# A change to a kernel

A Trainium2 kernel in raw Bass. Each change is traced through the code before it is run; then its result is given, and at the end why.

## The inputs

From the reference program:

~~~python
kernel_name = 'mk_decoder_postln_d1_seqx_r4_7a6ce6'
~~~

The reference program's inputs, by name, type and shape:

~~~text
x: float32 [4, 512, 256]
ctx_1024: float32 [4, 512, 256]
L0_attn_Wq: float32 [256, 256]
L0_attn_bq: float32 [256]
L0_attn_Wk: float32 [256, 256]
L0_attn_bk: float32 [256]
L0_attn_Wv: float32 [256, 256]
L0_attn_bv: float32 [256]
L0_attn_Wo: float32 [256, 256]
L0_attn_bo: float32 [256]
L0_xattn_Wq: float32 [256, 256]
L0_xattn_bq: float32 [256]
L0_xattn_Wk: float32 [256, 256]
L0_xattn_bk: float32 [256]
L0_xattn_Wv: float32 [256, 256]
L0_xattn_bv: float32 [256]
L0_xattn_Wo: float32 [256, 256]
L0_xattn_bo: float32 [256]
L0_ffn_gate_w: float32 [256, 8]
L0_ffn_gate_b: float32 [8]
L0_ffn_w1: float32 [8, 256, 1024]
L0_ffn_b1: float32 [8, 1024]
L0_ffn_w2: float32 [8, 1024, 256]
L0_ffn_b2: float32 [8, 256]
L0_ffn_ws1: float32 [256, 1024]
L0_ffn_bs1: float32 [1024]
L0_ffn_ws2: float32 [1024, 256]
L0_ffn_bs2: float32 [256]
~~~

## The kernel

This version passes the check below. Parts that the changes do not touch are left out, as marked.

~~~python
from contextlib import ExitStack
import concourse.bass as bass
from concourse import mybir
F = mybir.dt.float32
FR = mybir.dt.float32r
I32 = mybir.dt.int32
ACT = mybir.ActivationFunctionType
ALU = mybir.AluOpType
AX = mybir.AxisListType.X
P = 128
B, S, D = 4, 512, 256
T = B * S
NT = S // P
KD = D // P
# ... lines 15 to 28 left out
CT = 2 * P
CHUNKS = T // CT
# ... lines 31 to 36 stand in the diff
PAIRS = HALF // 2
STACK_DMAS = 3 + 2 * 3
def side_blocks(i):
    return [n for n in (i - 1, i + 1) if 0 <= n < NT]
def build(nc, x_d, xT_d, cT_d, w_d, brow_d, bcol_d, gate_w_d, gate_b_d,
          w1_d, b1T_d, w2_d, b2_d, ws1_d, bs1T_d, ws2_d, bs2_d, out_d):
    ctx = ExitStack()
    with ctx:
# ... lines 45 to 52 left out
        X = sb("X", [P, B * NT, D])
# ... lines 54 to 56 left out
        brow = sb("brow", [P, 3, D])
# ... lines 58 to 60 left out
        stats = sb("stats", [P, NT, 6])
        mv = sb("mv", [P, NT, 2])
        rstd = sb("rstd", [P, NT])
# ... lines 64 to 74 left out
        c_s = sb("c_s", [P, 2, KD, S], FR, att)
# ... lines 76 to 83 left out
        c_raw = sb("c_raw", [P, KD, S], F, att)
        v_wait = c_raw[:, :, :].rearrange("p k t -> p (k t)").rearrange("p (n d) -> p n d", n=NT)
        res = sb("res", [P, 2, NT, D], F, att)
# ... lines 87 to 135 left out
        R = {n: sb("r_" + n, [P, B * NT, E], F, mo) for n in
             ("t0", "oh1", "oh2", "lg2", "mask", "c0", "c1", "pos")}
# ... lines 138 to 156 left out
        sb("kept", [P, EW], F, fin)
# ... lines 158 to 161 left out
        fo = sb("fo", [P, B, NT, D], F, fin)
        fin.close()
# ... lines 164 to 170 stand in the diff
          g_ps g_out lg_ps lg_out lgT_ps lgT_out
          ws_in we_in eb_in r_step r_exp r_exp_in r_ps table_ready slots_ready
# ... lines 173 to 175 left out
          """.split()
# ... lines 177 to 182 left out
        def mm3(pe, out, lhs, rhs, first=True, last=True, check=False):
            for n, (a, b) in enumerate(PARTS):
# ... lines 185 to 188 left out
        def _(sp):
# ... lines 190 to 193 left out
            sp.dma_start(brow[:, :, :], brow_d.partition_broadcast(P)).then_inc(s["b_in"], 16)
# ... lines 195 to 198 left out
            for b in range(B):
                sp.dma_start(X[:, NT * b:NT * b + NT, :],
                             x_d[b * S:(b + 1) * S, :].rearrange("(n p) d -> p n d", p=P)).then_inc(s["x_in"], 16)
            sp.dma_start(c_raw[:, :, :], cT_d[:, 0:S].rearrange("(k p) t -> p k t", p=P)).then_inc(s["c_raw_in"], 16)
            sp.wait_ge(s["pad_set"], 4)
            sp.dma_start(slot_rows[:, 0:D].rearrange("(i p) d -> p i d", p=P),
                         attn[:, 0:1, :].broadcast_to([P, TILES, D])).then_inc(s["pad_out"], 16)
            sp.dma_start(slot_rows[:, D:].rearrange("(i p) d -> p i d", p=P), pad_end[:, :, :]).then_inc(s["pad_out"], 16)
            def rows_away(b, h):
                sp.wait_ge(s["qk2_lo"], 4 * b + 2 * h + 1)
                sp.dma_start(k_rows[h].rearrange("l p t -> p l t"), k_s[:, h, :, :].bitcast(F)).then_inc(k_away[h], 16)
                sp.wait_ge(s["qk2_lo"], 4 * b + 2 * h + 2)
# ... lines 211 to 228 left out
            def body(b, first, last):
# ... lines 230 to 247 left out
                if not last:
                    sp.wait_ge(s["v_set"], b + 1)
                    sp.dma_start(c_raw[:, :, :], cT_d[:, bass.ts(nb, S)].rearrange("(k p) t -> p k t", p=P))\
                        .then_inc(s["c_raw_in"], 16)
# ... lines 252 to 255 left out
            sp.wait_ge(s["w1_ps"], 2 * B)
# ... lines 257 to 261 left out
            sp.wait_ge(s["lgT_out"], B)
            sp.wait_ge(s["x_kept"], 2 * B)
# ... lines 264 to 281 left out
            def rows_ahead(i, q):
                t = 2 * i + q
                sp.wait_ge(s["xT_ps"], t + 1)
                sp.dma_start(xs[:, q, :], slot_rows[bass.ts(t + 2, P), 0:D]).then_inc(xs_in[q], 16)
# ... lines 286 to 309 left out
        def _(pool):
            def split(dst, src, free, hi, lo, n):
                for sem_, value in free:
                    pool.wait_ge(s[sem_], value)
                nc.gpsimd.tensor_tensor(dst[:, 0, :, :], src[:, :, :], zero[:, :, :].broadcast_to([P, KD, S]), ALU.add)\
                    .then_inc(s[hi], 1)
                pool.wait_ge(s[hi], n + 1)
                nc.gpsimd.tensor_tensor(dst[:, 1, :, :], src[:, :, :], dst[:, 0, :, :].bitcast(F), ALU.subtract)\
                    .then_inc(s[lo], 1)
            nc.gpsimd.memset(zero[:, :, :], 0.0).then_inc(s["zeroed"], 1)
            pool.wait_ge(s["zeroed"], 1)
# ... lines 321 to 340 left out
            for i in range(4):
                pool.wait_ge(s["wsplit_hi"], i + 1)
                nc.gpsimd.tensor_tensor(W_s[1][:, i, 1, :, :], raw2[:, i, :, :],
                                        W_s[1][:, i, 0, :, :].bitcast(F), ALU.subtract).then_inc(s["wsplit"], 1)
# ... lines 345 to 347 left out
            for b in range(B):
                Xb = X[:, NT * b:NT * b + NT, :]
                nc.gpsimd.tensor_tensor(Xb, Xb, brow[:, 0:1, :].broadcast_to([P, NT, D]), ALU.add)\
# ... lines 351 to 356 left out
            nc.gpsimd.memset(v_aug[:, :, :, DH:DH + 1], 1.0).then_inc(s["masks"], 1)
# ... lines 358 to 371 stand in the diff
                if not first:
                    pool.wait_ge(s["pv_done"], 8 * 2 * b)
                pool.wait_ge(s["v2_out"], 2 * b + 2)
                nc.gpsimd.tensor_tensor(v_aug[:, :, :, 0:DH], v_wait.rearrange("p n (h d) -> p n h d", d=DH),
# ... lines 376 to 398 stand in the diff
            nc.gpsimd.memset(ones[:, :], 1.0).then_inc(s["consts2"], 1)
# ... lines 400 to 418 left out
            nc.gpsimd.tensor_tensor(ws_s[:, 1, KD * HID:], ws[:, KD * HID:], ws_s[:, 0, KD * HID:].bitcast(F),
                                    ALU.subtract).then_inc(s["ws2_lo"], 1)
# ... lines 421 to 423 left out
            def scatter(v, q, first):
# ... lines 425 to 427 left out
                nc.gpsimd.tensor_copy(stage[:, q, :, 0:D], X[:, bass.ds(t, 1), :].broadcast_to([P, 2, D]))
# ... lines 429 to 445 left out
            for b in range(B):
                Xb = X[:, NT * b:NT * b + NT, :]
                nc.gpsimd.tensor_tensor(Xb, Xb, shared_y[:, NT * b:NT * b + NT, :], ALU.add).then_inc(s["x_sum"], 1)
            pool.wait_ge(s["meta_in"], 16)
            def rows_out(t, q):
                pool.wait_ge(s["y_out"], t + 1)
                nc.gpsimd.tensor_copy(yidx[:, q, :], meta[:, bass.ds(t, 1), 0]).then_inc(s["y_idx"], 1)
# ... lines 453 to 462 left out
            for b in range(B):
                if b + 1 < B:
                    y = yl[:, b + 1, :, 0, :]
                    pool.wait_ge(yl_in[b + 1], 16)
                    nc.gpsimd.tensor_tensor(y, y, X[:, NT * (b + 1):NT * (b + 2), :], ALU.add).then_inc(s["f_x"], 1)
# ... lines 468 to 470 left out
        def _(act):
            def copy(out, in_, name):
                nc.scalar.activation(out, in_, ACT.Copy).then_inc(s[name], 1)
            def copy_bias(out, in_, bias, name):
                nc.scalar.activation(out, in_, ACT.Identity, bias=bias).then_inc(s[name], 1)
            def glue_and_attention1(g, n):
                if g is not None:
                    act.wait_ge(s["cb_out"], 2 * g + 1)
                    local_weight(2 * g + 1, 1)
                if n is not None:
                    for j in range(4):
                        act.wait_ge(s["qk1_ps"], 4 * n + j + 1)
                        copy_bias((q1_s, c_s)[j // 2][:, 0, j % 2, :], ps[:, 4 + j, :],
                                  bcol[:, j // 2, j % 2:j % 2 + 1], "qk1_hi")
                    for j in range(2):
                        act.wait_ge(s["v1_ps"], 2 * n + j + 1)
                        copy(v_s[:, 0, 2 * j:2 * j + 2, :], ps[:, j, :].rearrange("p (n d) -> p n d", n=2), "v1_hi")
                if g is not None:
                    act.wait_ge(s["at_ps"], g + 1)
                    copy(a_s[:, 0, :, :], ps[:, 2:4, :], "at_hi")
                def expo(i):
                    act.wait_ge(s["s1_max"], NT * n + i + 1)
                    w = (i + 1) * P
                    nc.scalar.activation(probs[:, i, 0:w], ps[:, 4 + i, 0:w], ACT.Exp, bias=nmax[:, i:i + 1],
                                         accum_out=den[:, 0, i:i + 1]).then_inc(s["s1_exp"], 1)
                def turned(i):
                    act.wait_ge(s["pt_ps"], NT * n + i + 1)
                    at = i * (i + 1) // 2
                    copy(pT_s[:, 0, at:at + i + 1, :],
                         ps[:, PT_BANK[i], 0:(i + 1) * P].rearrange("p (j q) -> p j q", q=P), "pt_hi")
                if n is not None:
                    expo(0)
                    expo(1)
                    turned(0)
                    expo(2)
                    turned(1)
                    expo(3)
                    turned(2)
                    turned(3)
            def gate_rows(g, bank):
                act.wait_ge(s["g_ps"], g + 1)
                copy(x2T, ps[:, bank:bank + 2, :], "g_out")
            def project2(b, first, g):
                act.wait_ge(s["x1_ps"], b + 1)
                copy(a_s[:, 0, :, :], ps[:, 4:6, :], "x1_hi")
                if not first:
                    for h in range(2):
                        act.wait_ge(k_away[h], 16 * b)
                        act.wait_ge(q_away[h], 16 * b)
# ... lines 520 to 531 stand in the diff
                        m, i = u // 2, (u // 2) % NT
                        w = 2 * P * len(side_blocks(i))
                        bank = 2 if a is None and u % 2 else 4
                        at = 2 * UNITS * c + 2 * u
                        act.wait_ge(s["b_ps"], at + 1)
                        if m >= 2:
                            act.wait_ge(s["pv_done"], 8 * c + m - 1)
                        nc.scalar.activation(pT[:, m % 2, u % 2, 0:2 * P], ps[:, bank, 256:512], ACT.Exp, scale=SCALE2)\
                            .then_inc(s["b_exp"], 1)
                        act.wait_ge(s["b_ps"], at + 2)
                        nc.scalar.activation(pT[:, m % 2, u % 2, 2 * P:2 * P + w], ps[:, bank + 1, 0:w], ACT.Exp,
                                             scale=SCALE2).then_inc(s["b_exp"], 1)
                        if u == 9:
                            out_local(c, 0)
                    out_local(c, 1)
                if a is not None:
                    if free:
                        act.wait_ge(s["aug_in"], 64 * a)
                    act.wait_ge(s["augT_ps"], a + 1)
                    copy(augT[:, :], ps[0:4 * HALF, 2, :], "augT_out")
            def out_local(c, g):
                act.wait_ge(s["pv_done"], 8 * c + 4 * g + 4)
                copy(oT[:, g, 0, :], ps[:, 6, :], "oc_out")
            def local_weight(c, h):
                nc.scalar.activation(wloc[:, :, :], dloc[:, h, :, :], ACT.Exp, scale=-SCALE2).then_inc(s["w_exp"], 1)
            def body(b, first, last):
                half(2 * b, None if first else 2 * b - 1, not first)
                glue_and_attention1(None if first else b - 1, None if last else b + 1)
                half(2 * b + 1, 2 * b, True)
                if not first:
                    act.wait_ge(s["cb_out"], 2 * b)
                local_weight(2 * b, 0)
# ... lines 564 to 570 stand in the diff
            project2(0, True, None)
            body(0, True, False)
# ... lines 573 to 575 left out
            half(None, 2 * B - 1, True)
            glue_and_attention1(B - 1, None)
            gate_rows(B - 1, 2)
            def x_rows(c):
                nc.scalar.activation(xs[:, :, :], X[:, bass.ds(2 * c, 2), :], ACT.Copy).then_inc(s["sx_out"], 1)
            def x_turned(c, first=False):
# ... lines 582 to 584 left out
                copy(xT_full[:, :, :], ps[:, 7, :].rearrange("p (k t) -> p k t", k=KD), "sxT_out")
            def shared_gelu(c, first=False):
                for j in range(NH // 2):
# ... lines 588 to 590 left out
                    for i in range(2):
                        last = nc.scalar.activation(h_full[:, 2 * j + i, :], ps[:, j, i * CT:(i + 1) * CT], ACT.Gelu,
                                                    bias=b1T[:, 2 * j + i:2 * j + i + 1])
                    last.then_inc(s["sh_out"], 1)
            act.wait_ge(s["lgT_out"], B)
            act.wait_ge(s["x_kept"], 2 * B)
# ... lines 597 to 653 left out
            for b in range(B):
                act.wait_ge(s["f_bias"], b + 1)
                for n in range(NT):
                    last = nc.scalar.activation(fo[:, b, n, :], fo[:, b, n, :], ACT.Identity,
                                                scale=rstd_f[:, b, n:n + 1], bias=bias_f[:, b, n:n + 1])
                last.then_inc(s["f_out"], 1)
        @block.vector
        def _(dve):
            def lo_of(out, full, hi, name):
                nc.vector.tensor_tensor(out, full, hi.bitcast(F), ALU.subtract).then_inc(s[name], 1)
            def lo_of_bias(out, full, bias, hi, name):
                nc.vector.scalar_tensor_tensor(out=out, in0=full, scalar=bias, in1=hi.bitcast(F),
                                               op0=ALU.add, op1=ALU.subtract).then_inc(s[name], 1)
# ... lines 667 to 669 left out
            for i, scale in enumerate((SCALE1, 1.0)):
                nc.vector.tensor_scalar(qk_hi[:, i, :], qk[:, i, :], scale, None, ALU.mult).then_inc(s["w1_hi"], 1)
            for i, scale in enumerate((SCALE1, 1.0)):
                dve.wait_ge(s["w1_hi"], i + 1)
                nc.vector.scalar_tensor_tensor(out=W_s[0][:, i, 1, :, :].rearrange("p k n -> p (k n)"), in0=qk[:, i, :],
                                               scalar=scale, in1=qk_hi[:, i, :].bitcast(F),
                                               op0=ALU.mult, op1=ALU.subtract).then_inc(s["w1_lo"], 1)
            dve.wait_ge(s["b_in"], 64)
            nc.vector.tensor_scalar(bcol[:, 0, :], bcol[:, 0, :], SCALE1, None, ALU.mult).then_inc(s["bq_set"], 1)
# ... lines 679 to 681 left out
            dve.wait_ge(s["w1_hi"], 3)
            lo_of(W_s[0][:, 2, 1, :, :].rearrange("p k n -> p (k n)"), ps[:, 0, :], vo_hi, "w1_lo")
# ... lines 684 to 695 stand in the diff
                    last = nc.vector.bn_aggr(mv[:, n, :], stats[:, n, :])
# ... lines 697 to 708 stand in the diff
                    last = nc.vector.tensor_tensor(res[:, 1, 2 * j:2 * j + 2, :],
                                                   ps[:, 2 + j, :].rearrange("p (n d) -> p n d", n=2),
                                                   X[:, bass.ds(NT * b + 2 * j, 2), :], ALU.add)
                last.then_inc(s["ln_res"], 1)
            def residual1(b):
                dve.wait_ge(s["p1_den"], b + 1)
                for i in range(NT):
                    if i % 2 == 0:
                        dve.wait_ge(s["w1_ps"], 2 * b + i // 2 + 1)
                    last = nc.vector.scalar_tensor_tensor(
# ... lines 719 to 725 stand in the diff
                if n is not None:
                    for j in range(4):
                        dve.wait_ge(s["qk1_hi"], 4 * n + j + 1)
                        t = (q1_s, c_s)[j // 2]
# ... lines 730 to 742 left out
                def turned(i):
                    dve.wait_ge(s["pt_hi"], NT * n + i + 1)
                    at = i * (i + 1) // 2
                    lo_of(pT_s[:, 1, at:at + i + 1, :],
                          ps[:, PT_BANK[i], 0:(i + 1) * P].rearrange("p (j q) -> p j q", q=P),
                          pT_s[:, 0, at:at + i + 1, :], "pt_lo")
                if n is not None:
                    maximum(0)
                    maximum(1)
                    maximum(2)
                    turned(0)
# ... lines 754 to 760 stand in the diff
                    turned(3)
                    dve.wait_ge(s["s1_exp"], NT * n + NT)
# ... lines 763 to 772 stand in the diff
                nc.vector.tensor_scalar(lgT, ps[:, bank, 0:P], gate_b[:, 0:1], None, ALU.add).then_inc(s["lg_out"], 1)
            def gates(b, bank):
                dve.wait_ge(s["lgT_ps"], b + 1)
                nc.vector.tensor_copy(logits[:, bass.ts(b, NT), :],
                                      ps[:, bank, P:2 * P].rearrange("p (n e) -> p n e", e=32)[:, :, 0:E]).then_inc(s["lgT_out"], 1)
            def project2(b, g, c):
                dve.wait_ge(s["x1_hi"], b + 1)
                lo_of(a_s[:, 1, :, :], ps[:, 4:6, :], a_s[:, 0, :, :], "x1_lo")
# ... lines 781 to 798 stand in the diff
                        k0, nb = max(n - 1, 0), 3 if 0 < n < NT - 1 else 2
                        r0 = k0 - n + 1
                        dve.wait_ge(s["a_ps"], UNITS * a + u + 1)
# ... lines 802 to 812 stand in the diff
                    dve.wait_ge(s["a_red"], UNITS * a + UNITS)
                    nc.vector.tensor_reduce(ncross[:, :, :], mx[:, :, :, :], AX, ALU.min).then_inc(s["aug_step"], 1)
                    dve.wait_ge(s["aug_step"], at + 1)
                    nc.vector.tensor_tensor(dloc[:, h, :, :], mx[:, :, :, 1], ncross[:, :, :], ALU.subtract)
                    nc.vector.tensor_copy(aug[:, :, 0, :], ncross[:, :, :]).then_inc(s["aug_step"], 1)
                    dve.wait_ge(s["aug_step"], at + 2)
                    nc.vector.tensor_tensor(aug[:, :, 1, :], ncross[:, :, :], aug[:, :, 0, :].bitcast(F), ALU.subtract)
                    nc.vector.tensor_copy(aug[:, :, 2, :], dloc[:, h, :, :]).then_inc(s["aug_step"], 1)
                    dve.wait_ge(s["aug_step"], at + 3)
                    nc.vector.tensor_tensor(aug[:, :, 3, :], dloc[:, h, :, :], aug[:, :, 2, :].bitcast(F), ALU.subtract)\
                        .then_inc(s["aug_ready"], 1)
                elif c is not None:
                    out_cross(c, 0)
                if c is not None:
                    out_cross(c, 1)
            def combine(c, h):
# ... lines 829 to 842 left out
                link(nc.vector.tensor_tensor(cw[:, 0, :, :], wloc[:, :, :], l_loc, ALU.mult))
                link(nc.vector.tensor_tensor(cw[:, 1, :, :], cw[:, 0, :, :], l_side, ALU.add))
                link(nc.vector.reciprocal(cw[:, 2, :, :], cw[:, 1, :, :]))
                link(nc.vector.tensor_tensor(cw[:, 0, :, :], wloc[:, :, :], cw[:, 2, :, :], ALU.mult))
                nc.vector.tensor_tensor(cmb[:, :, :, :], part(1, 0, DH),
                                        cw[:, 2, :, :].unsqueeze(3).broadcast_to([P, NT, HALF, DH]), ALU.mult)
                link(nc.vector.tensor_tensor(cw[:, 1, :, :], cw[:, 0, :, :], cw[:, 3, :, :], ALU.add))
                av = attn[:, :, h * P:(h + 1) * P].rearrange("p n (j d) -> p n j d", d=DH)
                link(nc.vector.tensor_tensor(av, part(0, 0, DH),
                                             cw[:, 1, :, :].unsqueeze(3).broadcast_to([P, NT, HALF, DH]), ALU.mult))
# ... lines 853 to 869 stand in the diff
            with dve.Fori(1, B - 1) as b:
# ... lines 871 to 879 stand in the diff
            def link(ins):
# ... lines 881 to 883 left out
            def bc(x):
                return x[:, :].unsqueeze(2).broadcast_to([P, B * NT, E])
# ... lines 886 to 903 left out
            def y_out(c):
                dve.wait_ge(s["sy_ps"], c + 1)
                nc.vector.tensor_tensor(shared_y[:, bass.ds(2 * c, 2), :], ps[:, 4:6, 0:D],
                                        b2b[:, 0:1, :].broadcast_to([P, 2, D]), ALU.add).then_inc(s["sy_out"], 1)
            dve.wait_ge(s["lgT_out"], B)
# ... lines 909 to 913 left out
            dve.wait_ge(s["lgT_out"], B)
# ... lines 915 to 923 left out
            tt(r1["e2"][:, :], r1["m2"][:, :], r1["m1"][:, :], ALU.subtract).then_inc(s["r_exp_in"], 1)
            tt(R["mask"][:, :, :], R["oh1"][:, :, :], R["oh2"][:, :, :], ALU.add).then_inc(s["r_exp_in"], 1)
# ... lines 926 to 1000 left out
            def sums(b):
# ... lines 1002 to 1009 left out
                nc.vector.tensor_tensor(fo[:, b, :, :], yl[:, b, :, 0, :], yl[:, b, :, 1, :], ALU.add).then_inc(s["f_step"], 1)
# ... lines 1011 to 1019 left out
                nc.vector.tensor_scalar(var_f[:, b, :], mean_f[:, b, :, 1], EPS, None, ALU.add).then_inc(s["f_var"], 1)
            def bias(b):
                dve.wait_ge(s["f_pow"], b + 1)
                nc.vector.scalar_tensor_tensor(out=bias_f[:, b, :], in0=mean_f[:, b, :, 0], scalar=-1.0,
                                               in1=rstd_f[:, b, :], op0=ALU.mult, op1=ALU.mult).then_inc(s["f_bias"], 1)
            sums(0)
            for b in range(1, B):
                sums(b)
                bias(b - 1)
            bias(B - 1)
        @block.tensor
        def _(pe):
            def keep_clock(n, w=None, bank=5):
                w = W_s[1][:, 0, 0, :, :].rearrange("p k n -> p (k n)") if w is None else w
                for _ in range(n):
                    nc.tensor.matmul(ps[:, bank, :], w[:, 0:P], w, start=True, stop=True)
            def turn(bank, src, name):
                for n in range(NT):
                    for k in range(KD):
                        m = nc.tensor.transpose(ps[:, bank + k, n * P:(n + 1) * P], src(n)[:, k * P:(k + 1) * P], ident[:, :])
                m.then_inc(s[name], 1)
            def rows_of_res(slot):
                return lambda n: res[:, slot, n, :]
            def rows_of(bank, src, w, i, name):
                for n in range(NT):
                    for k in range(KD):
                        m = mm3(pe, ps[:, bank + n // 2, (n % 2) * D:(n % 2 + 1) * D],
                                lambda l: src[:, l, k, n * P:(n + 1) * P], lambda l: w[:, i, l, k, :],
# ... lines 1048 to 1054 stand in the diff
                    if n is None:
                        keep_clock(WARM)
                if n is not None:
                    if isinstance(n, int) and n == 0:
# ... lines 1059 to 1065 left out
                        for k in range(KD):
                            m = nc.tensor.matmul(ps[:, 1, 0:D], bcol[:, 2, k:k + 1].broadcast_to([P, P]),
# ... lines 1068 to 1078 left out
                if n is not None:
# ... lines 1080 to 1082 left out
                    rows_of(0, a_s, w, 2, "v1_ps")
# ... lines 1084 to 1087 left out
                if n is not None:
# ... lines 1089 to 1091 left out
                    for i in range(NT):
                        wd = max(i + 1, 2) * P
                        for k in range(KD):
                            m = mm3(pe, ps[:, 4 + i, 0:wd], lambda l: q1_s[:, l, k, i * P:(i + 1) * P],
                                    lambda l: c_s[:, l, k, 0:wd], k == 0, k == KD - 1)
                        nc.tensor.matmul(ps[:, 4 + i, i * P:(i + 1) * P], mask_s[:, 0, :], mask_s[:, 1, :],
                                         start=False, stop=True, skip_group_check=True).then_inc(s["s1_ps"], 1)
                if g is not None:
                    pe.wait_ge(s["at_lo"], g + 1)
                    rows_of(2, a_s, W_s[1], 3, "w2_ps")
                    if n is None:
                        keep_clock(WARM)
                if n is not None:
                    pe.wait_ge(s["v1_lo"], 2 * n + 2)
                    for i in range(NT):
# ... lines 1107 to 1110 left out
                        m.then_inc(s["pt_ps"], 1)
                    for i in range(NT):
                        pe.wait_ge(s["pt_lo"], NT * n + i + 1)
                        for j in range(i + 1):
                            m = mm3(pe, ps[:, i // 2, (i % 2) * D:(i % 2 + 1) * D],
                                    lambda l: pT_s[:, l, i * (i + 1) // 2 + j, :], lambda l: v_s[:, l, j, :], j == 0, j == i)
                        if i % 2:
# ... lines 1118 to 1127 stand in the diff
                    for n in range(NT):
                        m = nc.tensor.matmul(ps[32 * n:32 * n + E, bank, 0:P], gate_w[:, k, :], x2T[:, k, n * P:(n + 1) * P],
                                             start=k == 0, stop=k == KD - 1, skip_group_check=True)
                m.then_inc(s["lg_ps"], 1)
# ... lines 1132 to 1148 stand in the diff
                    if j == 1:
                        pe.wait_ge(s["x1_lo"], b + 1)
                    if j >= 2:
                        pe.wait_ge(s["qk2_lo"], 4 * b + j - 1)
                    src = (c_s, a_s)[j % 2]
                    for k in range(KD):
# ... lines 1155 to 1172 stand in the diff
                    if i == 0 and (full or g):
                        pe.wait_ge(s["oc_out"], 2 * c + g)
                    for j in range(4):
                        nc.tensor.matmul(ps[32 * j:32 * j + 32, 6, i * P:(i + 1) * P],
                                         v_aug[:, i, hc * HALF + 4 * g + j, :],
                                         pT[:, m % 2, j // 2, (j % 2) * P:(j % 2 + 1) * P],
                                         start=True, stop=True, skip_group_check=True)
                def pv_sides(m):
# ... lines 1181 to 1183 left out
                    if i == 0 and (full or g):
                        pe.wait_ge(s["os_out"], 2 * c + g)
                    w = len(sides) * P
                    for j in range(4):
                        out = ps[32 * j:32 * j + 32, 7, :].rearrange("p (n q) -> p n q", q=P)[:, sides[0]:sides[-1] + 1:2, :]
                        last = nc.tensor.matmul(
                            out, v_aug[:, i, hc * HALF + 4 * g + j, :],
# ... lines 1191 to 1193 left out
                if c is not None:
                    pe.wait_ge(s["k_ones"], 1)
                    pe.wait_ge(s["aug_in"], 64 * (c + 1))
                for u in range(UNITS):
                    if a is not None:
                        p, n = u // NT, u % NT
                        k0, nb = max(n - 1, 0), 3 if 0 < n < NT - 1 else 2
                        if u == 0:
                            pe.wait_ge(stacked[ha], 16 * STACK_DMAS * (b + 1))
                        if u >= 2:
                            pe.wait_ge(s["a_red"], UNITS * a + u - 1)
                        for j in range(2):
                            m = nc.tensor.matmul(ps[:, 2 * (u % 2) + j, 0:nb * P],
                                                 q_stack[0:96, ha * HALF + 2 * p + j, n * P:(n + 1) * P],
                                                 k_stack[0:96, ha * (HALF // 2) + p, k0 * P:(k0 + nb) * P],
                                                 start=True, stop=True)
                        m.then_inc(s["a_ps"], 1)
                    if c is not None:
                        g, i, p = u // 8, (u // 2) % NT, hc * (HALF // 2) + 2 * (u // 8) + u % 2
# ... lines 1213 to 1220 stand in the diff
                        qv = q_stack[:, 2 * p:2 * p + 2, :]
                        nc.tensor.matmul(ps[:, bank, 256:512].rearrange("p (h q) -> p h q", h=2),
# ... lines 1223 to 1227 left out
                        nc.tensor.matmul(ps[:, bank + 1, 0:w].rearrange("p (h n q) -> p h n q", h=2, q=P),
# ... lines 1229 to 1242 left out
            def turn_out(c):
                pe.wait_ge(s["oc_out"], 2 * c + 2)
                pe.wait_ge(s["os_out"], 2 * c + 2)
                for n in range(NT):
                    for k in range(2):
                        for g in range(2):
                            m = nc.tensor.transpose(ps[:, n, (2 * k + g) * P:(2 * k + g + 1) * P],
# ... lines 1250 to 1284 stand in the diff
            def turn_chunk(c, first=False):
# ... lines 1286 to 1450 left out
~~~

## The check

Each version is built for the chip and then run in the instruction-level simulator with its race detector on. The run must end, and the outputs must be finite and agree with the reference within bounds. A version can fail by a data race, a semaphore race, a deadlock, NaN or inf, wrong values, a read of memory that it has not written, or a refusal by the build. The simulator fills memory that was never written with NaN and refuses most reads of bytes that still belong to an earlier tile. The race detector takes semaphore waits and drains, with what follows from them, as order. Queue order serves between TensorE's matmuls and transposes, except in the row-tile case below; on another engine it does not order a compute instruction's write after an earlier compute instruction's read, whatever the distance. It also counts as data races, when nothing orders them, two engines on one PSUM bank and 32-partition quadrant, reads included; two matmuls from different row tiles of one tiling mode into one bank and quadrant; and two Pool instructions in which different Q7 cores both read or both write the same 16 partitions, the cores being counted from each operand's start partition. A wait on an engine's compute instruction covers its earlier compute instructions. Most reads of SBUF or PSUM bytes last written under another tensor's name are refused, padding included.

## Change 1, to the kernel above

~~~diff
--- before.py
+++ after.py
@@ -31,6 +31,8 @@
 EARLY = 4
 WARM = 24
 WARM_B = 16
+WARM_Q = 10
+WARM_G = 5
 WARM_E = 20
 ROW = D + 2
 PARTS = ((0, 0), (0, 1), (1, 0))
@@ -164,7 +166,7 @@
         ps = ctx.enter_context(nc.psum_tensor("ps", [P, 8, 512], F))
         names = """x_in w1_in w2_in w1_hi w1_lo wvo_ps bvo_ps bvo bq_set b_in x_raw_in c_raw_in wsplit wsplit_hi consts consts2 masks xbo pad_set pad_out
           xa_hi xa_lo qk1_ps qk1_hi qk1_lo v1_ps v1_hi v1_lo s1_ps s1_max s1_exp p1_den
-          pt_ps pt_hi pt_lo w1_ps ln_res ln_step ln_pow ln_out x_kept zeroed k_ones
+          pt_ps pt_hi pt_lo w1_ps ln_res ln_step ln_pow x1_out x2_sub x2_out x_kept zeroed k_ones
           x1_ps x1_hi x1_lo ctx_hi ctx_lo qk2_ps qk2_hi qk2_lo aug_in v_set
           a_ps a_red aug_step aug_ready augT_ps augT_out b_ps b_exp pv_done oc_out os_out
           cb_ps w_exp cb_step cb_out v2_ps v2_out at_ps at_hi at_lo w2_ps
@@ -358,14 +360,20 @@
             def norm_pow(c):
                 pool.wait_ge(s["ln_step"], 3 * c + 3)
                 nc.gpsimd.tensor_tensor(rstd[:, :], var_eps[:, :], half_pow[:, :], ALU.pow).then_inc(s["ln_pow"], 1)
-            def keep(b, c, bias):
-                pool.wait_ge(s["ln_out"], c + 1)
-                Xb = X[:, bass.ts(b, NT), :]
-                if bias:
-                    nc.gpsimd.tensor_tensor(Xb, res[:, 0, :, :], brow[:, 2:3, :].broadcast_to([P, NT, D]), ALU.add)\
-                        .then_inc(s["x_kept"], 1)
-                else:
-                    nc.gpsimd.tensor_copy(Xb, res[:, 1, :, :]).then_inc(s["x_kept"], 1)
+            def keep_x1(b):
+                pool.wait_ge(s["x1_out"], b + 1)
+                nc.gpsimd.tensor_tensor(X[:, bass.ts(b, NT), :], res[:, 0, :, :],
+                                        brow[:, 2:3, :].broadcast_to([P, NT, D]), ALU.add).then_inc(s["x_kept"], 1)
+            def norm_x2(g, c):
+                pool.wait_ge(s["ln_pow"], c + 1)
+                rows = res[:, 1, :, :]
+                nc.gpsimd.tensor_tensor(rows, rows, mv[:, :, 0:1].broadcast_to([P, NT, D]), ALU.subtract)\
+                    .then_inc(s["x2_sub"], 1)
+                pool.wait_ge(s["x2_sub"], g + 1)
+                nc.gpsimd.tensor_tensor(rows, rows, rstd[:, :].unsqueeze(2).broadcast_to([P, NT, D]), ALU.mult)\
+                    .then_inc(s["x2_out"], 1)
+                pool.wait_ge(s["x2_out"], g + 1)
+                nc.gpsimd.tensor_copy(X[:, bass.ts(g, NT), :], res[:, 1, :, :]).then_inc(s["x_kept"], 1)
             def body(b, first, last):
                 if not last:
                     split(a_s, x_raw, (("x_raw_in", 16 * b + 32), ("qk2_ps", 4 * b + 4)), "xa_hi", "xa_lo", b + 1)
@@ -376,23 +384,24 @@
                                         brow[:, 1:2, :].rearrange("p o (h d) -> p o h d", d=DH)
                                         .broadcast_to([P, NT, HEADS, DH]), ALU.add)\
                     .then_inc(s["v_set"], 1)
+                if not last:
+                    norm_pow(1 if first else 2 * b)
+                    keep_x1(b + 1)
+                    split(c_s, c_raw, (("w1_ps", 2 * b + 4), ("c_raw_in", 16 * b + 32)), "ctx_hi", "ctx_lo", b + 1)
                 if not first:
-                    norm_pow(2 * b)
-                    keep(b - 1, 2 * b, False)
-                if not last:
-                    norm_pow(2 * b + 1)
-                    keep(b + 1, 2 * b + 1, True)
-                    split(c_s, c_raw, (("w1_ps", 2 * b + 4), ("c_raw_in", 16 * b + 32)), "ctx_hi", "ctx_lo", b + 1)
+                    c = 2 * b if last else 2 * b + 1
+                    norm_pow(c)
+                    norm_x2(b - 1, c)
             norm_pow(0)
             split(c_s, c_raw, (("w1_ps", 2), ("c_raw_in", 16)), "ctx_hi", "ctx_lo", 0)
-            keep(0, 0, True)
+            keep_x1(0)
             pool.wait_ge(s["masks"], 4)
             body(0, True, False)
             with pool.Fori(1, B - 1) as b:
                 body(b, False, False)
             body(B - 1, False, True)
             norm_pow(2 * B - 1)
-            keep(B - 1, 2 * B - 1, False)
+            norm_x2(B - 1, 2 * B - 1)
             pool.wait_ge(s["lgT_out"], B)
             pool.wait_ge(s["x_kept"], 2 * B)
             nc.gpsimd.memset(upper[:, :], 1.0).then_inc(s["consts2"], 1)
@@ -520,12 +529,13 @@
                 for j, (dst, blk) in enumerate(((k_s, 0), (q_s, 0), (k_s, 1), (q_s, 1))):
                     act.wait_ge(s["qk2_ps"], 4 * b + j + 1)
                     copy_bias(dst[:, blk, 0, :], ps[:, 7 - j % 2, :], bcol[:, 4 - j % 2, blk:blk + 1], "qk2_hi")
-                    if j == 0 and g is not None:
-                        gate_rows(g, 0)
-                act.wait_ge(s["ctx_lo"], b + 1)
-                for i in range(2):
-                    act.wait_ge(s["v2_ps"], 2 * b + i + 1)
-                    copy(v_wait[:, 2 * i:2 * i + 2, :], ps[:, 4 + i, :].rearrange("p (n d) -> p n d", n=2), "v2_out")
+                    if j == 1:
+                        act.wait_ge(s["ctx_lo"], b + 1)
+                        for i in range(2):
+                            act.wait_ge(s["v2_ps"], 2 * b + i + 1)
+                            copy(v_wait[:, 2 * i:2 * i + 2, :], ps[:, 4 + i, :].rearrange("p (n d) -> p n d", n=2), "v2_out")
+                    if j == 2 and g is not None:
+                        gate_rows(g, 4)
             def half(a, c, free):
                 if c is not None:
                     for u in range(UNITS):
@@ -564,7 +574,7 @@
                 if not last:
                     project2(b + 1, False, None if first else b - 1)
                 else:
-                    gate_rows(b - 1, 0)
+                    gate_rows(b - 1, 4)
             act.wait_ge(s["b_in"], 64)
             act.wait_ge(s["bq_set"], 1)
             glue_and_attention1(None, 0)
@@ -684,12 +694,12 @@
             dve.wait_ge(s["bvo_ps"], 1)
             nc.vector.tensor_tensor(brow[:, 0, :], ps[:, 1, 0:D], brow[:, 0, :], ALU.add).then_inc(s["bvo"], 1)
             nc.vector.memset(k_stack[96:P, :, :].bitcast(F), 1.0).then_inc(s["k_ones"], 1)
-            def norm_stats(c, slot):
+            def norm_stat(n, slot, c=None):
+                last = nc.vector.bn_stats(stats[:, n, :], res[:, slot, n, :])
+                if c is not None:
+                    last.then_inc(s["ln_step"], 1)
+            def norm_var(c):
                 at = 3 * c
-                dve.wait_ge(s["ln_res"], c + 1)
-                for n in range(NT):
-                    last = nc.vector.bn_stats(stats[:, n, :], res[:, slot, n, :])
-                last.then_inc(s["ln_step"], 1)
                 dve.wait_ge(s["ln_step"], at + 1)
                 nc.vector.memset(var_eps[:, :], 0.0)
                 for n in range(NT):
@@ -697,12 +707,28 @@
                 last.then_inc(s["ln_step"], 1)
                 dve.wait_ge(s["ln_step"], at + 2)
                 nc.vector.tensor_scalar(var_eps[:, :], mv[:, :, 1], EPS, None, ALU.add).then_inc(s["ln_step"], 1)
-            def norm_apply(c, slot):
-                dve.wait_ge(s["ln_pow"], c + 1)
-                for n in range(NT):
-                    last = nc.vector.tensor_scalar(res[:, slot, n, :], res[:, slot, n, :], mv[:, n, 0:1], rstd[:, n:n + 1],
-                                                   ALU.subtract, ALU.mult)
-                last.then_inc(s["ln_out"], 1)
+            def norm_x1(n, c):
+                if n == 0:
+                    dve.wait_ge(s["ln_pow"], c + 1)
+                last = nc.vector.tensor_scalar(res[:, 0, n, :], res[:, 0, n, :], mv[:, n, 0:1], rstd[:, n:n + 1],
+                                               ALU.subtract, ALU.mult)
+                if n == NT - 1:
+                    last.then_inc(s["x1_out"], 1)
+            def norms(u, c1, c2, done):
+                if u == 0:
+                    dve.wait_ge(s["ln_res"], done)
+                stats1, var1, rows1 = ((0, 1, 2, 3), 4, (6, 7, 8, 10)) if c1 is not None else ((), None, ())
+                stats2, var2 = (((5, 11, 12, 13), 14) if c1 is not None else ((0, 1, 2, 3), 4)) if c2 is not None else ((), None)
+                if u in stats1:
+                    norm_stat(stats1.index(u), 0, c1 if u == stats1[-1] else None)
+                if u in stats2:
+                    norm_stat(stats2.index(u), 1, c2 if u == stats2[-1] else None)
+                if u == var1:
+                    norm_var(c1)
+                if u == var2:
+                    norm_var(c2)
+                if u in rows1:
+                    norm_x1(rows1.index(u), c1)
             def residual2(b):
                 for j in range(2):
                     dve.wait_ge(s["w2_ps"], 2 * b + j + 1)
@@ -719,7 +745,7 @@
                         out=res[:, 0, i, :], in0=ps[:, i // 2, (i % 2) * D:(i % 2 + 1) * D], scalar=den[:, 1, i:i + 1],
                         in1=X[:, bass.ds(NT * b + i, 1), :].rearrange("p o d -> p (o d)"), op0=ALU.mult, op1=ALU.add)
                 last.then_inc(s["ln_res"], 1)
-            def glue_and_attention1(g, n, cg, cn):
+            def glue_and_attention1(g, n, kept):
                 first = isinstance(n, int) and n == 0
                 if g is not None:
                     combine(2 * g + 1, 1)
@@ -754,7 +780,7 @@
                     maximum(3)
                     turned(1)
                 if g is not None:
-                    dve.wait_ge(s["x_kept"], cg if cn is None else cg - 1)
+                    dve.wait_ge(s["x_kept"], kept)
                     residual2(g)
                 if n is not None:
                     turned(2)
@@ -763,10 +789,8 @@
                     nc.vector.reciprocal(den[:, 1, :], den[:, 0, :]).then_inc(s["p1_den"], 1)
                     if first:
                         dve.wait_ge(s["xbo"], B)
-                    elif g is None:
-                        dve.wait_ge(s["x_kept"], cn)
                     else:
-                        dve.wait_ge(s["x_kept"], cn - 1)
+                        dve.wait_ge(s["x_kept"], kept)
                     residual1(n)
             def gate_logits(g, bank):
                 dve.wait_ge(s["lg_ps"], g + 1)
@@ -781,18 +805,17 @@
                 for j, (t, blk) in enumerate(((k_s, 0), (q_s, 0), (k_s, 1), (q_s, 1))):
                     dve.wait_ge(s["qk2_hi"], 4 * b + j + 1)
                     lo_of_bias(t[:, blk, 1, :], ps[:, 7 - j % 2, :], bcol[:, 4 - j % 2, blk:blk + 1], t[:, blk, 0, :], "qk2_lo")
-                    if j == 0 and g is not None:
-                        gate_logits(g, 3)
                     if j == 1 and c is not None:
                         if g is None:
                             dve.wait_ge(s["pad_out"], 32)
-                        else:
-                            gates(g, 3)
                         combine(c, 0)
+                if g is not None:
+                    gate_logits(g, 7)
+                    gates(g, 7)
             def out_cross(c, g):
                 dve.wait_ge(s["pv_done"], 8 * c + 4 * g + 4)
                 nc.vector.tensor_copy(oT[:, g, 1, :], ps[:, 7, :]).then_inc(s["os_out"], 1)
-            def half(a, c, h, norms=()):
+            def half(a, c, h, ln=None):
                 if a is not None:
                     for u in range(UNITS):
                         p, n = u // NT, u % NT
@@ -802,11 +825,8 @@
                         nc.vector.tensor_reduce(mx[:, n, 2 * p:2 * p + 2, r0:r0 + nb],
                                                 ps[:, 2 * (u % 2):2 * (u % 2) + 2, 0:nb * P].rearrange("p h (b k) -> p h b k", k=P),
                                                 AX, ALU.max, negate=True).then_inc(s["a_red"], 1)
-                        for k, (ln, slot) in enumerate(norms):
-                            if u == 1 + 3 * k:
-                                norm_stats(ln, slot)
-                            if u == 3 + 3 * k:
-                                norm_apply(ln, slot)
+                        if ln is not None:
+                            norms(u, *ln)
                         if u == 9 and c is not None:
                             out_cross(c, 0)
                     at = 3 * a
@@ -853,17 +873,22 @@
                 nc.vector.tensor_tensor(av, av, cmb[:, :, :, :], ALU.add).then_inc(s["cb_out"], 1)
             def body(b, first, last):
                 half(2 * b, None if first else 2 * b - 1, 0)
-                glue_and_attention1(None if first else b - 1, None if last else b + 1, 2 * b, 2 * b + 1)
-                half(2 * b + 1, 2 * b, 1, (() if first else ((2 * b, 1),)) + (() if last else ((2 * b + 1, 0),)))
+                glue_and_attention1(None if first else b - 1, None if last else b + 1, 1 if first else 2 * b)
+                half(2 * b + 1, 2 * b, 1, (1, None, 2) if first else (None, 2 * b, 2 * b + 1) if last
+                     else (2 * b, 2 * b + 1, 2 * b + 2))
                 if not last:
                     project2(b + 1, None if first else b - 1, 2 * b)
                 else:
-                    gate_logits(b - 1, 3)
-                    gates(b - 1, 3)
                     combine(2 * b, 0)
-            glue_and_attention1(None, 0, None, 0)
-            norm_stats(0, 0)
-            norm_apply(0, 0)
+                    gate_logits(b - 1, 7)
+                    gates(b - 1, 7)
+            glue_and_attention1(None, 0, None)
+            dve.wait_ge(s["ln_res"], 1)
+            for n in range(NT):
+                norm_stat(n, 0, 0 if n == NT - 1 else None)
+            norm_var(0)
+            for n in range(NT):
+                norm_x1(n, 0)
             project2(0, None, None)
             dve.wait_ge(s["masks"], 2)
             body(0, True, False)
@@ -871,9 +896,11 @@
                 body(b, False, False)
             body(B - 1, False, True)
             half(None, 2 * B - 1, 1)
-            glue_and_attention1(B - 1, None, 2 * B - 1, None)
-            norm_stats(2 * B - 1, 1)
-            norm_apply(2 * B - 1, 1)
+            glue_and_attention1(B - 1, None, 2 * B - 1)
+            dve.wait_ge(s["ln_res"], 2 * B)
+            for n in range(NT):
+                norm_stat(n, 1, 2 * B - 1 if n == NT - 1 else None)
+            norm_var(2 * B - 1)
             gate_logits(B - 1, 4)
             gates(B - 1, 4)
             k = [0]
@@ -1048,7 +1075,7 @@
                                 k == 0, k == KD - 1)
                     if n % 2:
                         m.then_inc(s[name], 1)
-            def glue_and_attention1(g, n, cg, cn):
+            def glue_and_attention1(g, n, done):
                 w = W_s[0]
                 if g is not None:
                     turn_out(2 * g + 1)
@@ -1118,10 +1145,9 @@
                             m.then_inc(s["w1_ps"], 1)
                     if g is None:
                         keep_clock(WARM, w[:, 0, 0, :, :].rearrange("p k n -> p (k n)"))
-                if n is not None:
-                    pe.wait_ge(s["ln_res"], cn + 1)
-                elif cg is not None:
-                    pe.wait_ge(s["ln_res"], cg + 1)
+                if g is not None and n is not None:
+                    keep_clock(WARM_G)
+                pe.wait_ge(s["ln_res"], done)
             def gate_logits(g, bank):
                 pe.wait_ge(s["g_out"], g + 1)
                 for k in range(KD):
@@ -1132,17 +1158,15 @@
             def gates(g, bank):
                 pe.wait_ge(s["lg_out"], g + 1)
                 nc.tensor.transpose(ps[:, bank, P:2 * P], lgT, ident[:, :]).then_inc(s["lgT_ps"], 1)
-            def project2(b, cn, c, g):
+            def project2(b, c, g):
                 w = W_s[1]
                 if c is None:
                     pe.wait_ge(s["wsplit"], 4)
                 else:
                     pe.wait_ge(s["oc_out"], 2 * c + 2)
                     pe.wait_ge(s["os_out"], 2 * c + 2)
-                pe.wait_ge(s["ln_out"], cn + 1)
+                pe.wait_ge(s["x1_out"], b + 1)
                 turn(4, rows_of_res(0), "x1_ps")
-                if g is not None:
-                    turn(0, rows_of_res(1), "g_ps")
                 for j, blk in enumerate((0, 0, 1, 1)):
                     if j == 0:
                         pe.wait_ge(s["ctx_lo"], b + 1)
@@ -1155,18 +1179,24 @@
                         m = mm3(pe, ps[:, 7 - j % 2, :], lambda l: w[:, 1 - j % 2, l, k, blk * P:(blk + 1) * P],
                                 lambda l: src[:, l, k, :], k == 0, k == KD - 1)
                     m.then_inc(s["qk2_ps"], 1)
-                    if j == 0 and g is not None:
-                        gate_logits(g, 3)
                     if j == 1:
-                        if g is not None:
-                            gates(g, 3)
-                            pe.wait_ge(s["lgT_out"], g + 1)
                         if c is not None:
                             pe.wait_ge(s["augT_out"], c + 2)
                             turn_out(c)
-                rows_of(4, c_s, w, 2, "v2_ps")
+                        rows_of(4, c_s, w, 2, "v2_ps")
+                    if j == 2:
+                        pe.wait_ge(s["v2_out"], 2 * b + 2)
+                        if g is not None:
+                            pe.wait_ge(s["x2_out"], g + 1)
+                            turn(4, rows_of_res(1), "g_ps")
+                if g is not None:
+                    pe.wait_ge(s["qk2_lo"], 4 * b + 3)
+                    gate_logits(g, 7)
+                keep_clock(WARM if c is None else WARM_Q)
+                if g is not None:
+                    gates(g, 7)
                 pe.wait_ge(s["qk2_lo"], 4 * b + 4)
-            def half(b, a, c, ha, hc, full, v2=None):
+            def half(b, a, c, ha, hc, full):
                 def pv_local(m):
                     g, i = m // NT, m % NT
                     pe.wait_ge(s["b_exp"], 2 * (UNITS * c + 2 * m + 2) - 1)
@@ -1213,8 +1243,6 @@
                         bank = 2 if a is None and u % 2 else 4
                         old = u - 1 if a is not None else u - 2
                         waits = old >= 0 or (a is not None and full)
-                        if u == 0 and v2 is not None:
-                            pe.wait_ge(s["v2_out"], v2)
                         if waits:
                             pe.wait_ge(s["b_exp"], 2 * (UNITS * c + old) + 1)
                         sides = side_blocks(i)
@@ -1250,35 +1278,35 @@
                                                     oT[:, g, k, n * P:(n + 1) * P], ident[:, :])
                 m.then_inc(s["cb_ps"], 1)
             def body(b, first, last):
-                half(b, 2 * b, None if first else 2 * b - 1, 0, 1, not first, 2 * b + 2)
-                if first:
-                    pe.wait_ge(s["v2_out"], 2 * b + 2)
+                half(b, 2 * b, None if first else 2 * b - 1, 0, 1, not first)
                 pe.wait_ge(s["augT_out"], 2 * b + 1)
-                glue_and_attention1(None if first else b - 1, None if last else b + 1, 2 * b, 2 * b + 1)
+                glue_and_attention1(None if first else b - 1, None if last else b + 1,
+                                    2 if first else 2 * b + 1 if last else 2 * b + 2)
                 pe.wait_ge(s["v_set"], b + 1)
                 half(b, 2 * b + 1, 2 * b, 1, 0, not first)
                 if not last:
-                    project2(b + 1, 2 * b + 1, 2 * b, None if first else b - 1)
+                    project2(b + 1, 2 * b, None if first else b - 1)
                 else:
                     pe.wait_ge(s["oc_out"], 4 * b + 2)
-                    pe.wait_ge(s["ln_out"], 2 * b + 1)
-                    turn(0, rows_of_res(1), "g_ps")
-                    gate_logits(b - 1, 3)
-                    gates(b - 1, 3)
-                    pe.wait_ge(s["lgT_out"], b)
+                    pe.wait_ge(s["os_out"], 4 * b + 2)
                     pe.wait_ge(s["augT_out"], 2 * b + 2)
                     turn_out(2 * b)
-                    keep_clock(WARM_B)
+                    pe.wait_ge(s["x2_out"], b)
+                    turn(4, rows_of_res(1), "g_ps")
+                    keep_clock(WARM_B, bank=6)
+                    gate_logits(b - 1, 7)
+                    keep_clock(WARM_G, bank=6)
+                    gates(b - 1, 7)
                 pe.wait_ge(s["cb_out"], 2 * b + 1)
-            glue_and_attention1(None, 0, None, 0)
-            project2(0, 0, None, None)
+            glue_and_attention1(None, 0, 1)
+            project2(0, None, None)
             body(0, True, False)
             with pe.Fori(1, B - 1) as b:
                 body(b, False, False)
             body(B - 1, False, True)
             half(None, None, 2 * B - 1, 0, 1, True)
-            glue_and_attention1(B - 1, None, 2 * B - 1, None)
-            pe.wait_ge(s["ln_out"], 2 * B)
+            glue_and_attention1(B - 1, None, 2 * B)
+            pe.wait_ge(s["x2_out"], B)
             turn(2, rows_of_res(1), "g_ps")
             gate_logits(B - 1, 4)
             gates(B - 1, 4)
~~~

### Trace

1. The diff, in order.
- New counts WARM_Q=10 and WARM_G=5. Semaphore `ln_out` becomes `x1_out`, `x2_sub` and `x2_out`.
- Pool: `keep` becomes `keep_x1` (res slot 0 to X) and `norm_x2` (subtract, multiply and copy on res slot 1). Body order changes: x1 first, then split of c_s, then x2.
- ACT: the v2 copies move to j==1, and `gate_rows` to j==2 on banks 4-5. The last body also uses bank 4.
- DVE: the norms are spread over units u. `glue` takes `kept`. The gate reads move to bank 7, after combine. Buffers are stats, mv, var_eps, rstd and res.
- PE: ln_res waits become `done`. The x2 turn moves to banks 4-5, gate logits to bank 7, and v2 to j==1. The waits on `v2_out` at half and on `lgT_out` are removed, and keep_clock is added on banks 5 and 6.

2. Do the `ln_res` counts match? The increments are residual1(0)=1, body 0: 2, body 1: 3 and 4, body 2: 5 and 6, body 3: 7, tail: 8. DVE waits for `done` of 2, 4, 6, 7 and 8. PE waits for 1, 2, 4, 6, 7 and 8. All match.

3. Do the norm numbers match? `ln_step` gets 3 increments per norm. DVE runs c = 0; 1; 2,3; 4,5; 6; 7. Pool runs norm_pow(0), then 1, then 2b and 2b+1 (2,3,4,5), then 6 and 7. In a middle trip DVE at u=6 waits `ln_pow >= 2b+1`, and Pool reaches norm_pow(2b) without needing c2. No cycle is found.

4. `x_kept`: keep_x1(0)=1, body 0: 2, body 1: 3 and 4, body 2: 5 and 6, body 3: 7, tail: 8. DVE waits for 1, 2, 4, 6 and 7. At body 2, 4 covers Pool's copy of x2(0) out of res slot 1 before residual2(1) overwrites it, and 3 covers keep_x1(2) before residual1(3) overwrites slot 0. The counts hold.

5. Are DVE's own scratch buffers reused safely?
- stats[:,0] is rewritten at u=5. bn_aggr read it at u=4, and norm_var(c1) then waited `ln_step >= at+2`. Closed.
- mv is rewritten at u=14, after norm_x1 read it at u=6, 7, 8 and 10. norm_var(c2) waits for the increment of bn_stats at u=13, which covers the earlier reads. Closed.
- var_eps: `ln_pow >= c1+1` was waited at u=6. Closed.
- rstd is written by norm_pow(c2) only after `ln_step >= 3*c2+3`, beyond the norm_x1 reads. Closed.

6. norm_x2 is in place on Pool. All operands are in SBUF and fp32. The multiply waits `x2_sub >= g+1`, and the copy waits `x2_out >= g+1`. The next rstd write follows that wait, so it is ordered after the multiply's read. mv is next written by DVE after `lg_ps`, which follows g_out, g_ps and x2_out. Closed.

7. Banks in project2(b).
- x1 lands in 4-5. PE waits `x1_lo` at j==1, and then v2 is written to 4-5.
- At j==2 PE waits `v2_out >= 2b+2`, then turns x2 into 4-5. gate_logits waits `g_out`, so keep_clock on bank 5 follows ACT's read. With g None, `v2_out` alone is enough.
- The qk2 blocks use 7, 6, 7, 6. gate_logits(g,7) waits `qk2_lo >= 4b+3`, DVE's read of the third block. turn_out uses 0-3 after `augT_out`.
- Only E rows of each quadrant are written by the gate matmuls, while DVE reads all 128. Bank 7 already holds finite qk2 data in every row.
Aliasing of x2T and lgT stands in omitted lines and is not judged.

8. Who protects DVE's final gate read of bank 7, now that `pe.wait_ge(s["lgT_out"], ...)` is gone? DVE `gates` waits `lgT_ps`, then reads `ps[:, bank, P:2 * P]` with bank 7 and increments `lgT_out`. The next PE write to bank 7 is in pv_sides.
In a middle trip, project2 ends with `qk2_lo >= 4b+4`. That increment precedes gates on DVE, so it does not cover the read. The next half has a = 2b, however, and at u=2 PE waits `a_red >= UNITS*a+1`. That reduce follows gates in DVE's queue, and a wait covers earlier instructions. pv of m=0 needs units 0 and 1; its exact placement is in omitted lines. The middle trip appears closed.

9. The last body, b=3. DVE now runs `combine(2 * b, 0)`, which increments `cb_out` to 7, and only then gate_logits(2,7) and gates(2,7). PE runs gate_logits, keep_clock on bank 6, gates(2,7), then `pe.wait_ge(s["cb_out"], 2 * b + 1)`, which is 7. That value is reached before DVE's gates read, so it orders nothing about it. In the old code `lgT_out >= b` stood there.

10. PE goes on to half(None, None, 7, 0, 1, True). With a None there is no `a_red` wait. Remaining waits:
- `k_ones`, old.
- `aug_in >= 512`, fed from the DVE aug work of a=7, before combine and gates.
- `b_exp`, from ACT, whose printed waits are `b_ps` and `pv_done`, both from PE.
- for bank 7 at i==0, `os_out >= 2c+g` = 14, which PE already waited for as 4b+2 = 14 before turn_out.
None follows DVE's gates. pv_sides(0) writes `ps[32 * j:32 * j + 32, 7, :]`, all four quadrants of bank 7.

11. Could ACT carry the order? ACT's gate_rows(2,4) precedes gate_logits, and its next waits are on PE. `oc_out >= 14` was also met earlier. The omitted lines 1181-1183 begin pv_sides and show nothing that could be relied on. On the printed lines, DVE's read of bank 7 and PE's write to it are unordered. The Trainium skill's PSUM page says that TensorE writing and VectorE reading one bank and quadrant together raises a collision, with semaphores needed per bank.

12. The tail: after half, glue(B-1) goes on to `ln_res >= 8`, then `x2_out >= 4`, and turns into banks 2-3 after residual2 has read them. Clean.

13. Weighing: counts, norms and in-place updates hold. The fault met first is the last body's gates read of bank 7 against pv_sides of the final half. Many matmuls lie between them, so the values would likely stay right, but the race detector goes by order and not by time. The forecast is a data race.

Verdict before the run: it fails with a data race (chance of passing: 10 in 100).

### Result

The version failed with a data race.

~~~text
PsumBankConflict: PSUM bank conflict (core 0): PE WRITE(ps) and the earlier DVE READ(ps) both use PSUM bank 7, partitions 0-31, and nothing orders them: the earlier instruction is DVE instruction #459 and engine PE is only synchronized with DVE instructions through #458.
Prior Instruction I-3117 : DVE TensorCopy wait:S[s_lgT_ps]>=3 out=[dt.float32@logits_set+64:[[128, 128], [1, 32]]] in=[dt.float32@ps_set+3712:[[4096, 128], [32, 4], [1, 8]]]  update:S[s_lgT_out]++1
Current Instruction I-6062 :  PE Matmult wait:S[s_os_out]>=14 out=[dt.float32@ps_set+3712:[[4096, 32], [1, 128]]] in=[dt.float32@pT_set+256:[[3072, 128], [1, 128]], dt.float32@v_aug_set+256:[[2048, 128], [1, 32]]] start_tensor_calc=True stop_tensor_calc=True tile_size=(128, 32) tile_position=(0, 0) 
~~~

## Trying a fix

Steps 9 and 10 found it: DVE #459 is the `gates` read of bank 7 (`lgT_ps` >= 3), and the `os_out` >= 14 matmul is `pv_sides`. PE must wait for `lgT_out` >= b, 3, after the last body's `gates`; the middle trips have `a_red`.

~~~diff
--- before.py
+++ after.py
@@ -1298,4 +1298,5 @@
                     keep_clock(WARM_G, bank=6)
                     gates(b - 1, 7)
+                    pe.wait_ge(s["lgT_out"], b)
                 pe.wait_ge(s["cb_out"], 2 * b + 1)
             glue_and_attention1(None, 0, 1)
~~~

In the last body b is 3, and the copy for g = 2 is the third increment of `lgT_out`, so the wait covers the bank 7 read before `pv_sides` writes. It adds no cycle: that copy needs only PE's transpose, already issued, and DVE's earlier work. The new wait changes no count. The risk left is a fault hidden in the final half or tail, where left-out lines place `x2T` and `lgT`. Chance of passing: 87 in 100.

The patched version passed the check.

The run confirms that PE's wait for `lgT_out` >= 3 orders the read before the write, and that nothing else in this check was hidden behind the fault; the patched version was not run on a chip. It cures the fault. It holds the whole final half behind DVE's gates copy, although only the writes to bank 7 need that order. No other printed place needs mending: the middle trips passed as they were.

## Why change 1 failed

The Trainium skill's PSUM page gives the rule: a semaphore must order two engines on one bank and quadrant. If they overlap on a chip, the page says, the read can return wrong data and the run ends with status 1004; whether they would overlap here was not run. Before the change the gate logits sat in bank 3, and PE waited for `lgT_out` >= b after `gates`, ahead of `turn_out`.

The trace in hindsight. Steps 9 and 10 decided it. One slip: step 2 says "DVE waits for `done` of 2, 4, 6, 7 and 8", but DVE's `done` takes only 2, 4, 6 and 7. The 8 is the tail's own wait for `ln_res`, and the list leaves out the prologue's wait for 1. It does not touch the verdict.

Step 8 left the middle trip only "appears closed", with the placement in left-out lines. The patched version adds no wait there and passed, so the doubt is settled for the check. Step 11 rightly relied on nothing in the left-out lines that begin `pv_sides`; the failing run shows they hold no saving wait. Step 13's "the values would likely stay right" was a guess at timing that no run shows.

To carry over. When a change moves a PSUM read to another bank and drops the wait on that read's completion, check each later access by another engine to the same quadrants of the new bank, above all in the last trip, where the next phase may lack the waits that cover the loop's middle trips.
